# A change to a kernel

A Trainium2 kernel in Tile. Each change is traced through the code before it is run; then its result is given, and at the end why.

## The inputs

From the reference program:

~~~python
kernel_name = 'mk_conv_preact_d1_conv_nchw256_8b64b0'
def setup_inputs(seed: int = 0):
    np.random.seed(seed)
    _w = jnp.asarray
    def _rec_inputs():
        import jax
        import jax.numpy as jnp
        _gk = jax.random.key(seed)
        x = 7.22e-05 + 1 * jax.random.normal(jax.random.fold_in(_gk, 1), (32, 256, 32, 32), jnp.float32)
        return x
    x = _rec_inputs()
    def _L0_conv_setup():
        import jax, jax.numpy as jnp
        import numpy as np
        N_HEADS = 8
        EMBED_C = 256
        OUT_C = 256
        MASK_CENTER = True
        def _to_multihead(t):
            B, C, S = t.shape
            return jnp.transpose(t.reshape(B, N_HEADS, C // N_HEADS, S), (0, 1, 3, 2))
        key = jax.random.key(seed)
        ks = jax.random.split(key, 5)
        B, C, H, W = (32, 256, 32, 32)
        x = jax.random.normal(ks[0], (B, C, H, W), dtype=jnp.float32)
        s = 1.0 / np.sqrt(C)
        q_w = jax.random.normal(ks[1], (EMBED_C, C), dtype=jnp.float32) * s
        q_b = jax.random.normal(ks[2], (EMBED_C,), dtype=jnp.float32) * s
        kv_w = jax.random.normal(ks[3], (EMBED_C + OUT_C, C), dtype=jnp.float32) * s
        kv_b = jax.random.normal(ks[4], (EMBED_C + OUT_C,), dtype=jnp.float32) * s
        return {'x': x, 'q_w': q_w, 'q_b': q_b, 'kv_w': kv_w, 'kv_b': kv_b}
    _L0_conv_all = _L0_conv_setup()
    _L0_conv_in = {k: v for k, v in _L0_conv_all.items() if k in ('q_w', 'q_b', 'kv_w', 'kv_b', )}
    del _L0_conv_all
    return {
        "x": x,
        "L0_conv_q_w": _L0_conv_in["q_w"],
        "L0_conv_q_b": _L0_conv_in["q_b"],
        "L0_conv_kv_w": _L0_conv_in["kv_w"],
        "L0_conv_kv_b": _L0_conv_in["kv_b"],
    }
~~~

## The kernel

This version passes the check below.

~~~python
import math
from contextlib import ExitStack
import concourse.bass as bass
import concourse.tile as tile
from concourse import mybir
from concourse.masks import make_identity
from concourse._compat import with_exitstack
F32 = mybir.dt.float32
I32 = mybir.dt.int32
AF = mybir.ActivationFunctionType
ALU = mybir.AluOpType
AX = mybir.AxisListType
ENG = mybir.EngineType
PSUM = bass.MemoryType.PSUM
P = 128
HD = 32
CPG = 8
HALF = 512
MASKED = -10000.0
LOWEST = -1.0e30
SUM_MIN = 1.0e-20
SUM_MAX = 1.0e20
ROW = 64
LAG = 2
@with_exitstack
def tile_norm_attention_residual(
    ctx: ExitStack,
    tc: tile.TileContext,
    x: bass.AP,
    q_w: bass.AP,
    q_b: bass.AP,
    kv_w: bass.AP,
    kv_b: bass.AP,
    out: bass.AP,
):
    nc = tc.nc
    B, C, H, W = x.shape
    S = H * W
    NG = C // P
    NB = S // P
    NH = S // HALF
    BPH = HALF // P
    SCALE = 1.0 / math.sqrt(HD)
    const = ctx.enter_context(tc.tile_pool(name="const", bufs=1))
    x_in = x.rearrange("b (g p) h w -> b p g (h w)", p=P)
    x_out = out.rearrange("b (g p) h w -> b p g (h w)", p=P)
    ident = const.tile([P, P], F32, name="ident")
    make_identity(nc, ident)
    ones = const.tile([P, 1], F32, name="ones")
    nc.gpsimd.memset(ones, 1.0)
    power = const.tile([P, NG], F32, name="power")
    nc.gpsimd.memset(power, -0.5)
    pick = const.tile([P, HD], F32, name="pick")
    nc.gpsimd.memset(pick, 1.0)
    avg = const.tile([P, P // CPG, CPG], F32, name="avg")
    nc.gpsimd.memset(avg, 1.0 / CPG)
    nc.gpsimd.affine_select(
        out=avg, in_=avg, pattern=[[-CPG, P // CPG], [0, CPG]],
        compare_op=ALU.is_ge, fill=0.0, base=0, channel_multiplier=1,
    )
    nc.gpsimd.affine_select(
        out=avg, in_=avg, pattern=[[CPG, P // CPG], [0, CPG]],
        compare_op=ALU.is_ge, fill=0.0, base=CPG - 1, channel_multiplier=-1,
    )
    avg = avg.rearrange("p a b -> p (a b)")
    in_range = const.tile([P, ROW], F32, name="in_range")
    nc.gpsimd.memset(in_range, 1.0)
    eps = const.tile([P, 1], F32, name="eps")
    nc.gpsimd.memset(eps, 1e-5)
    wT = const.tile([P, NG, 3 * C], F32, name="wT")
    qk_bias = const.tile([P, 2, NG], F32, name="qk_bias")
    v_bias_col = const.tile([P, NG], F32, name="v_bias_col")
    v_bias = const.tile([P, C], F32, name="v_bias")
    def load_weights():
        with tc.tile_pool(name="wload", bufs=3) as wload, tc.tile_pool(name="ps_w", bufs=2, space=PSUM) as ps_w:
            wns = [wload.tile([P, NG, C], F32, tag="wn", name=f"wn_{n}") for n in range(3)]
            for wn, w in zip(wns, (q_w, kv_w[0:C], kv_w[C : 2 * C])):
                nc.scalar.dma_start(out=wn, in_=w.rearrange("(o p) c -> p o c", p=P))
            nc.scalar.dma_start(out=qk_bias[:, 0, :], in_=q_b.rearrange("(g p) -> p g", p=P))
            nc.scalar.dma_start(out=qk_bias[:, 1, :], in_=kv_b[0:C].rearrange("(g p) -> p g", p=P))
            nc.scalar.dma_start(out=v_bias_col, in_=kv_b[C : 2 * C].rearrange("(g p) -> p g", p=P))
            nc.scalar.dma_start(out=v_bias, in_=kv_b[C : 2 * C].rearrange("(o c) -> o c", o=1).broadcast_to([P, C]))
            nc.gpsimd.tensor_scalar_mul(qk_bias[:, 0, :], qk_bias[:, 0, :], SCALE)
            for n, wn in enumerate(wns):
                for cc in range(NG):
                    pt = ps_w.tile([P, C], F32, tag="pt", name=f"wt_{n}_{cc}")
                    for o in range(NG):
                        nc.tensor.transpose(pt[:, o * P : (o + 1) * P], wn[:, o, cc * P : (cc + 1) * P], ident)
                    nc.scalar.copy(wT[:, cc, n * C : (n + 1) * C], pt)
    def unshifted():
        live = {}
        xpool = tc.alloc_tile_pool(name="xpool", bufs=4)
        def load(b):
            live["x", b] = xpool.tile([P, NG, S], F32, tag="x", name=f"x_{b}")
            for g in range(NG):
                nc.sync.dma_start(out=live["x", b][:, g, :], in_=x_in[b, :, g, :])
        for b in range(min(2, B)):
            load(b)
        load_weights()
        work = tc.alloc_tile_pool(name="work", bufs=2)
        qkpool = tc.alloc_tile_pool(name="qkpool", bufs=4)
        epool = tc.alloc_tile_pool(name="epool", bufs=4)
        small = tc.alloc_tile_pool(name="small", bufs=2)
        dram = tc.alloc_tile_pool(name="dram", bufs=2, space=bass.MemoryType.DRAM)
        ps_s = tc.alloc_tile_pool(name="ps_s", bufs=3, space=PSUM)
        ps_o = tc.alloc_tile_pool(name="ps_o", bufs=1, space=PSUM)
        ps_m = tc.alloc_tile_pool(name="ps_m", bufs=1, space=PSUM)
        pools = [xpool, work, qkpool, epool, small, dram, ps_s, ps_o, ps_m]
        def misc(name):
            return ps_m.tile([P, HALF], F32, tag="misc", name=name)
        def product(out, lhsT, rhs, start=True, stop=True):
            for c in range(P // HD):
                part = slice(HD * c, HD * (c + 1))
                nc.tensor.matmul(
                    out[part], lhsT=lhsT[:, part], rhs=rhs, start=start, stop=stop, skip_group_check=True
                )
        def norm_channels(b, g):
            if g == 0:
                live["mv", b] = small.tile([P, NG, 2], F32, tag="mv", name=f"mv_{b}")
            st = small.tile([P, NH, 6], F32, tag="st", name=f"st_{b}_{g}")
            for c in range(NH):
                nc.vector.bn_stats(st[:, c, :], live["x", b][:, g, c * HALF : (c + 1) * HALF])
            nc.vector.bn_aggr(live["mv", b][:, g, :], st)
        def norm_mean(b):
            mv = live["mv", b]
            pm = misc(f"pm_{b}")
            product(pm[:, :NG], avg, mv[:, :, 0])
            mean = small.tile([P, NG], F32, tag="mean", name=f"mean_{b}")
            nc.scalar.copy(mean, pm[:, :NG])
            live["mean", b] = mean
        def norm_deviation(b):
            mv, mean = live["mv", b], live["mean", b]
            dev = small.tile([P, NG], F32, tag="dev", name=f"dev_{b}")
            nc.vector.tensor_sub(dev, mv[:, :, 0], mean)
            nc.vector.tensor_mul(dev, dev, dev)
            nc.vector.tensor_add(dev, dev, mv[:, :, 1])
            live["dev", b] = dev
        def norm_variance(b):
            pv = misc(f"pv_{b}")
            product(pv[:, :NG], avg, live.pop(("dev", b)))
            rstd = small.tile([P, NG], F32, tag="rstd", name=f"rstd_{b}")
            nc.scalar.activation(rstd, pv[:, :NG], AF.Identity, bias=eps)
            live["rstd", b] = rstd
        def norm_rstd(b):
            nc.gpsimd.tensor_tensor(live["rstd", b], live["rstd", b], power, ALU.pow)
        def norm_apply(b, cols):
            if cols.start == 0:
                live["xn", b] = work.tile([P, NG, S], F32, tag="xn", name=f"xn_{b}")
            mean, rstd = live["mean", b], live["rstd", b]
            for g in range(NG):
                nc.vector.tensor_scalar(
                    live["xn", b][:, g, cols], live["x", b][:, g, cols],
                    mean[:, g : g + 1], rstd[:, g : g + 1], ALU.subtract, ALU.mult,
                )
        def project_qk(b, g, n, hf):
            key = ("qk"[n], b, g)
            if hf == 0:
                live[key] = qkpool.tile([P, S], F32, tag="qk"[n], name=f"{'qk'[n]}_{b}_{g}")
            cols = slice(hf * HALF, (hf + 1) * HALF)
            pp = misc(f"pp_{b}_{g}_{n}_{hf}")
            for cc in range(NG):
                product(
                    pp, wT[:, cc, n * C + g * P : n * C + (g + 1) * P], live["xn", b][:, cc, cols],
                    start=cc == 0, stop=cc == NG - 1,
                )
            nc.scalar.activation(
                live[key][:, cols], pp, AF.Identity, bias=qk_bias[:, n, g : g + 1], scale=(SCALE, 1.0)[n],
            )
        def project_v(b, n):
            if n == 0:
                live["v", b] = work.tile([P, NB, C], F32, tag="v", name=f"v_{b}")
            pp = misc(f"ppv_{b}_{n}").rearrange("p (s c) -> p s c", c=C)
            for s in range(2):
                for cc in range(NG):
                    product(
                        pp[:, s, :], live["xn", b][:, cc, (2 * n + s) * P : (2 * n + s + 1) * P],
                        wT[:, cc, 2 * C : 3 * C], start=cc == 0, stop=cc == NG - 1,
                    )
            nc.scalar.copy(live["v", b][:, 2 * n : 2 * n + 2, :], pp)
        def projections(b):
            qk = [[lambda g=g, hf=hf, n=n: project_qk(b, g, n, hf) for n in range(2)] for g in range(NG) for hf in range(NH)]
            v = [lambda n=n: project_v(b, n) for n in range(NB // 2)]
            return qk[0] + v[:1] + qk[1] + v[1:3] + qk[2] + v[3:] + qk[3]
        def blocks(hf, k):
            d = k - hf * BPH
            own = slice(max(d, 0) * P, HALF)
            if d == 1:
                return [(k, own, own), (k + 2, slice(0, P), slice(HALF - P, HALF))]
            return [(k, own, own)]
        def scores(b, g, hf, k):
            q, kk = live["q", b, g], live["k", b, g]
            d = k - hf * BPH
            tag = "e0" if k == 0 else "e"
            e = epool.tile([P, 4, HALF], F32, tag=tag, bufs=2 if k == 0 else None, name=f"{tag}_{b}_{g}_{hf}_{k}")
            pairs = [ps_s.tile([P, 2, HALF], F32, tag="sT", name=f"sT_{b}_{g}_{hf}_{k}_{a}") for a in range(2)]
            for kb, cols, of in blocks(hf, k):
                for j in range(4):
                    rows = slice(HD * j, HD * (j + 1))
                    nc.tensor.matmul(
                        pairs[j // 2][:, j % 2, cols], lhsT=kk[rows, kb * P : (kb + 1) * P],
                        rhs=q[rows, hf * HALF + of.start : hf * HALF + of.stop],
                        start=True, stop=True, skip_group_check=True,
                    )
            c0 = 2 * P if d == 2 else 0
            for a in range(2):
                nc.scalar.activation(e[:, 2 * a : 2 * a + 2, c0:], pairs[a][:, :, c0:], AF.Exp)
            if d >= 0:
                n = 2 if d == 1 else 1
                diagonal = e[:, :, c0 : c0 + n * P].rearrange("p j (n q) -> p j n q", q=P)
                nc.gpsimd.affine_select(
                    out=diagonal, in_=diagonal, pattern=[[0, 4], [0, n], [1, P]],
                    compare_op=ALU.is_gt, fill=0.0, base=0, channel_multiplier=-1,
                )
                if k == 0:
                    nc.gpsimd.memset(e[0:1, :, 0:1], 1.0)
            live["e", b, g, hf, k] = e
        def values(b, g, hf, k):
            last = k == hf * BPH + 2
            e = live.pop(("e", b, g, hf, k))
            if k == 0:
                live["acc"] = ps_o.tile([P, HALF], F32, tag="acc", name=f"acc_{b}_{g}_{hf}")
                live["sum", b, g, hf] = e
            acc, total = live["acc"], live["sum", b, g, hf]
            for kb, cols, of in blocks(hf, k):
                for j in range(4):
                    h = 4 * g + j
                    nc.tensor.matmul(
                        acc[HD * j : HD * (j + 1), of], lhsT=live["v", b][:, kb, h * HD : (h + 1) * HD],
                        rhs=e[:, j, cols], start=k == 0, stop=last, skip_group_check=True,
                    )
                if k:
                    nc.vector.tensor_add(total[:, :, of], total[:, :, of], e[:, :, cols])
            if last:
                if (g, hf) == (0, 0):
                    live["num", b] = work.tile([P, NG, S], F32, tag="num", name=f"num_{b}")
                nc.scalar.copy(live["num", b][:, g, hf * HALF : (hf + 1) * HALF], acc)
        def sums(b, g, hf):
            n = NH * g + hf
            total = live.pop(("sum", b, g, hf))
            pd = misc(f"pd_{b}_{n}")
            for j in range(4):
                nc.tensor.matmul(
                    pd[HD * j : HD * (j + 1), :], lhsT=pick, rhs=total[:, j, :],
                    start=True, stop=True, skip_group_check=True,
                )
            den = small.tile([P, HALF], F32, tag="den", name=f"den_{b}_{n}")
            nc.scalar.copy(den, pd)
            live["pd", b] = pd
            if n == 0:
                live["sums", b] = dram.tile([4, 4, HALF], F32, tag="sums", name=f"sums_{b}")
            nc.sync.dma_start(out=live["sums", b][n], in_=den[::HD, :])
        def spread_rows(t):
            return t.rearrange("n j (r c) -> (n j r) c", c=ROW)
        def gather(b, ns):
            if ns.start == 0:
                live["rows", b] = small.tile([P, ROW], F32, tag="rows", name=f"rows_{b}")
            part = slice(ns.start * HD, ns.stop * HD)
            nc.sync.dma_start(out=live["rows", b][part], in_=spread_rows(live["sums", b])[part])
        def check_sums(b, ns):
            part = slice(ns.start * HD, ns.stop * HD)
            rows, ok = live["rows", b][part], in_range[part]
            nc.vector.scalar_tensor_tensor(ok, rows, SUM_MIN, ok, ALU.is_ge, ALU.mult)
            nc.vector.scalar_tensor_tensor(ok, rows, SUM_MAX, ok, ALU.is_le, ALU.mult)
        def invert(b, ns):
            part = slice(ns.start * HD, ns.stop * HD)
            inv = small.tile([P, ROW], F32, tag="inv", name=f"inv_{b}")
            nc.vector.reciprocal(inv[part], live["rows", b][part])
            live["inv", b] = dram.tile([4, 4, HALF], F32, tag="inv", name=f"inverses_{b}")
            nc.sync.dma_start(out=spread_rows(live["inv", b])[part], in_=inv[part])
            live["rb", b] = work.tile([P, NG, S], F32, tag="rb", name=f"rb_{b}")
            for n in ns:
                g, hf = divmod(n, NH)
                nc.sync.dma_start(
                    out=live["rb", b][:, g, hf * HALF : (hf + 1) * HALF],
                    in_=live["inv", b][n].unsqueeze(1).broadcast_to([4, HD, HALF]),
                )
        def finish(b, n, within=slice(0, HALF)):
            g, hf = divmod(n, NH)
            cols = slice(hf * HALF + within.start, hf * HALF + within.stop)
            num, rb, xt = live["num", b], live["rb", b], live["x", b]
            nc.vector.tensor_mul(rb[:, g, cols], num[:, g, cols], rb[:, g, cols])
            nc.vector.scalar_tensor_tensor(
                rb[:, g, cols], rb[:, g, cols], v_bias_col[:, g : g + 1], xt[:, g, cols], ALU.add, ALU.add
            )
            if cols.start == 0:
                nc.vector.tensor_copy(rb[:, g, 0:1], xt[:, g, 0:1])
            nc.sync.dma_start(out=x_out[b, :, g, cols], in_=rb[:, g, cols])
        def finish_last(b):
            g, hf = NG - 1, NH - 1
            for c in range(2):
                within = slice(c * HALF // 2, (c + 1) * HALF // 2)
                nc.vector.reciprocal(
                    live["rb", b][:, g, hf * HALF + within.start : hf * HALF + within.stop], live["pd", b][:, within]
                )
                finish(b, 3, within)
        per = [(g, hf, k) for g in range(NG) for hf in range(NH) for k in range(hf * BPH + 3)]
        steps = [(b, *s) for b in range(B) for s in per]
        N = len(per)
        at, after = {}, {}
        def when(i, f, where=at):
            where.setdefault(i, []).append(f)
        def prepare(b, whens):
            both = [slice(hf * HALF, (hf + 1) * HALF) for hf in range(NH)]
            for n, f in zip(whens, (
                lambda: norm_channels(b, 0), lambda: norm_channels(b, 1), lambda: norm_mean(b),
                lambda: norm_deviation(b), lambda: norm_variance(b), lambda: norm_rstd(b),
                lambda: norm_apply(b, both[0]), lambda: norm_apply(b, both[1]),
            )):
                if n is None:
                    f()
                else:
                    when(n, f)
        PROJECT = (-6, -5, -3, -2, -1, 1, 4, 5, 7, 8, 9, 11)
        PREPARE = (-36, -35, -30, -29, -20, -19, -18, -18)
        SUMS = LAG + 2
        FINISH = (N + 11, N + 12, N + 14, N + 15)
        every = range(4)
        with tc.manual_schedule(engines={ENG.PE, ENG.Activation, ENG.DVE, ENG.Pool}):
            prepare(0, [None] * 8)
            for n, f in zip((None, None, 0, 0, 1, 1) + PROJECT[6:], projections(0)):
                if n is None:
                    f()
                else:
                    when(n, f)
            if B > 1:
                prepare(1, (None, None, 2, 3, 6, 7, 8, 9))
            for b in range(B):
                first, last = b * N, b == B - 1
                if b >= 1:
                    for n, f in zip(PROJECT, projections(b)):
                        when(first + n, f)
                if b >= 2:
                    when(max(first - 2 * N - 2, 0), lambda b=b: load(b))
                    prepare(b, [first + n for n in PREPARE])
                for s, (g, hf, k) in enumerate(per):
                    if k == hf * BPH + 2:
                        n = first + s + (LAG if last and s == N - 1 else SUMS)
                        when(n, lambda b=b, g=g, hf=hf: sums(b, g, hf), after)
                if not last:
                    when(first + N + 4, lambda b=b: gather(b, every))
                    when(first + N + 6, lambda b=b: check_sums(b, every))
                    when(first + N + 6, lambda b=b: invert(b, every))
                    for n in every:
                        when(first + FINISH[n], lambda b=b, n=n: finish(b, n))
                else:
                    when(first + N - 4, lambda b=b: gather(b, every[:3]), after)
                    when(first + N - 2, lambda b=b: check_sums(b, every[:3]))
                    when(first + N - 2, lambda b=b: invert(b, every[:3]))
                    for n in every[:3]:
                        when(first + N + n - 1, lambda b=b, n=n: finish(b, n))
                    when(first + N + LAG, lambda b=b: gather(b, every[3:]))
                    when(first + N + LAG, lambda b=b: finish_last(b))
                    when(first + N + LAG, lambda b=b: check_sums(b, every[3:]))
            for i in range(max(max(at), max(after), len(steps) + LAG) + 1):
                if i < len(steps):
                    scores(*steps[i])
                for f in at.get(i, ()):
                    f()
                if LAG <= i < len(steps) + LAG:
                    values(*steps[i - LAG])
                for f in after.get(i, ()):
                    f()
            worst = const.tile([P, 1], F32, name="worst")
            nc.vector.tensor_reduce(worst, in_range, AX.X, ALU.min)
            pc = misc("pc")
            nc.tensor.matmul(pc[0:1, 0:1], lhsT=worst, rhs=ones, start=True, stop=True)
            outside = const.tile([1, 1], I32, name="outside")
            nc.vector.tensor_scalar(outside, pc[0:1, 0:1], -1.0, float(P), ALU.mult, ALU.add)
        for p in reversed(pools):
            p.release()
        return outside
    def shifted():
        with ExitStack() as inner:
            pool = inner.enter_context(tc.tile_pool(name="g_pool", bufs=1))
            rows = inner.enter_context(tc.tile_pool(name="g_rows", bufs=2))
            ps_a = inner.enter_context(tc.tile_pool(name="g_ps_a", bufs=2, space=PSUM))
            ps_b = inner.enter_context(tc.tile_pool(name="g_ps_b", bufs=2, space=PSUM))
            ps_c = inner.enter_context(tc.tile_pool(name="g_ps_c", bufs=2, space=PSUM))
            masked_bias = pool.tile([P, 1], F32, name="masked_bias")
            nc.gpsimd.memset(masked_bias, MASKED)
            hidden_i = pool.tile([P, NB], I32, name="hidden_i")
            nc.gpsimd.iota(hidden_i, pattern=[[-P, NB]], base=S, channel_multiplier=-1)
            hidden = pool.tile([P, NB], F32, name="hidden")
            nc.vector.tensor_copy(hidden, hidden_i)
            mask = pool.tile([P, P], F32, name="mask")
            nc.gpsimd.memset(mask, 0.0)
            nc.gpsimd.affine_select(
                out=mask, in_=mask, pattern=[[-1, P]],
                compare_op=ALU.is_gt, fill=LOWEST, base=0, channel_multiplier=1,
            )
            with tc.For_i(0, B, 1) as b:
                xt = pool.tile([P, NG, S], F32, name="g_x")
                nc.sync.dma_start(out=xt, in_=x_in[bass.ds(b, 1)].rearrange("o p g s -> p (o g) s"))
                mv = rows.tile([P, NG, 2], F32, name="g_mv")
                for g in range(NG):
                    st = rows.tile([P, NH, 6], F32, name="g_st")
                    for c in range(NH):
                        nc.vector.bn_stats(st[:, c, :], xt[:, g, c * HALF : (c + 1) * HALF])
                    nc.vector.bn_aggr(mv[:, g, :], st)
                pm = ps_c.tile([P, HALF], F32, tag="c", name="g_pm")
                nc.tensor.matmul(pm[:, :NG], lhsT=avg, rhs=mv[:, :, 0], start=True, stop=True)
                mean = rows.tile([P, NG], F32, name="g_mean")
                nc.vector.tensor_copy(mean, pm[:, :NG])
                dev = rows.tile([P, NG], F32, name="g_dev")
                nc.vector.tensor_sub(dev, mv[:, :, 0], mean)
                nc.vector.tensor_mul(dev, dev, dev)
                nc.vector.tensor_add(dev, dev, mv[:, :, 1])
                pv = ps_c.tile([P, HALF], F32, tag="c", name="g_pv")
                nc.tensor.matmul(pv[:, :NG], lhsT=avg, rhs=dev, start=True, stop=True)
                rstd = rows.tile([P, NG], F32, name="g_rstd")
                nc.vector.tensor_scalar_add(rstd, pv[:, :NG], 1e-5)
                nc.gpsimd.tensor_tensor(rstd, rstd, power, ALU.pow)
                xn = pool.tile([P, NG, S], F32, name="g_xn")
                for g in range(NG):
                    nc.vector.tensor_scalar(
                        xn[:, g, :], xt[:, g, :], mean[:, g : g + 1], rstd[:, g : g + 1], ALU.subtract, ALU.mult
                    )
                v = pool.tile([P, NB, C], F32, name="g_v")
                for k in range(NB):
                    pp = ps_c.tile([P, HALF], F32, tag="c", name="g_ppv")
                    for cc in range(NG):
                        nc.tensor.matmul(
                            pp[:, :C], lhsT=xn[:, cc, k * P : (k + 1) * P], rhs=wT[:, cc, 2 * C : 3 * C],
                            start=cc == 0, stop=cc == NG - 1,
                        )
                    nc.vector.tensor_add(v[:, k, :], pp[:, :C], v_bias)
                y = pool.tile([P, NG, S], F32, name="g_y")
                for g in range(NG):
                    qk = []
                    for n in range(2):
                        t = pool.tile([P, S], F32, name=f"g_{'qk'[n]}")
                        for hf in range(NH):
                            pp = ps_c.tile([P, HALF], F32, tag="c", name="g_pp")
                            for cc in range(NG):
                                nc.tensor.matmul(
                                    pp, lhsT=wT[:, cc, n * C + g * P : n * C + (g + 1) * P],
                                    rhs=xn[:, cc, hf * HALF : (hf + 1) * HALF], start=cc == 0, stop=cc == NG - 1,
                                )
                            nc.scalar.activation(
                                t[:, hf * HALF : (hf + 1) * HALF], pp, AF.Identity,
                                bias=qk_bias[:, n, g : g + 1], scale=(SCALE, 1.0)[n],
                            )
                        qk.append(t)
                    q, kk = qk
                    for i in range(NB):
                        n_k = (i + 1) * P
                        acc = ps_c.tile([P, HALF], F32, tag="c", name="g_acc")
                        for j in range(4):
                            part = slice(HD * j, HD * (j + 1))
                            h = 4 * g + j
                            sc = ps_a.tile([P, S], F32, tag="sc", name="g_sc")
                            for k0 in range(0, n_k, HALF):
                                k1 = min(k0 + HALF, n_k)
                                nc.tensor.matmul(
                                    sc[:, k0:k1], lhsT=q[part, i * P : (i + 1) * P], rhs=kk[part, k0:k1],
                                    start=True, stop=True,
                                )
                            diagonal = sc[:, i * P : n_k]
                            nc.vector.tensor_add(diagonal, diagonal, mask)
                            shift = rows.tile([P, 1], F32, name="g_shift")
                            nc.vector.tensor_reduce(shift, sc[:, :n_k], AX.X, ALU.max)
                            nc.vector.tensor_scalar(shift, shift, -1.0, -MASKED, ALU.mult, ALU.min)
                            rest = rows.tile([P, 1], F32, name="g_rest")
                            nc.scalar.activation(rest, shift, AF.Exp, bias=masked_bias)
                            nc.vector.tensor_mul(rest, rest, hidden[:, i : i + 1])
                            e = rows.tile([P, S], F32, name="g_e")
                            total = rows.tile([P, 1], F32, name="g_total")
                            nc.scalar.activation(e[:, :n_k], sc[:, :n_k], AF.Exp, bias=shift, accum_out=total)
                            nc.vector.tensor_add(total, total, rest)
                            nc.vector.reciprocal(total, total)
                            nc.vector.tensor_scalar(e[:, :n_k], e[:, :n_k], total, None, ALU.mult)
                            eT = rows.tile([P, NB, P], F32, name="g_eT")
                            for k in range(i + 1):
                                pt = ps_b.tile([P, P], F32, tag="pt", name="g_pt")
                                nc.tensor.transpose(pt, e[:, k * P : (k + 1) * P], ident)
                                nc.vector.tensor_copy(eT[:, k, :], pt)
                            for k in range(i + 1):
                                nc.tensor.matmul(
                                    acc[part, :P], lhsT=v[:, k, h * HD : (h + 1) * HD], rhs=eT[:, k, :],
                                    start=k == 0, stop=k == i, skip_group_check=True,
                                )
                        cols = slice(i * P, n_k)
                        nc.vector.tensor_add(y[:, g, cols], xt[:, g, cols], acc[:, :P])
                nc.sync.dma_start(out=x_out[bass.ds(b, 1)].rearrange("o p g s -> p (o g) s"), in_=y)
    outside = unshifted()
    again = nc.values_load(outside[0:1, 0:1], min_val=0, max_val=P)
    with tc.If(again > 0):
        shifted()
_INS = ["x", "L0_conv_q_w", "L0_conv_q_b", "L0_conv_kv_w", "L0_conv_kv_b"]
def kernel(**inputs):
    import numpy as _np
    import concourse.bacc as _bacc
    import concourse.tile as _tile
    from concourse import mybir as _mybir
    from concourse.bass_utils import run_bass_kernel_spmd as _run
    nc = _bacc.Bacc("TRN2", target_bir_lowering=False, num_devices=1)
    arrays, args = {}, []
    for name in _INS:
        a = _np.ascontiguousarray(inputs[name])
        arrays[f"in_{name}_dram"] = a
        args.append(nc.dram_tensor(f"in_{name}_dram", a.shape, _mybir.dt.from_np(a.dtype), kind="ExternalInput").ap())
    shape = inputs["x"].shape
    args.append(nc.dram_tensor("out_0_dram", shape, _mybir.dt.float32, kind="ExternalOutput").ap())
    with _tile.TileContext(nc) as tc:
        tile_norm_attention_residual(tc, *args)
    r = _run(nc, [arrays], core_ids=[0])
    return r.results[0]["out_0_dram"]
~~~

## The check

Each version is built for the chip and then run in the instruction-level simulator with its race detector on. The run must end, and the outputs must be finite and agree with the reference within bounds. A version can fail by a data race, a semaphore race, a deadlock, NaN or inf, wrong values, a read of memory that it has not written, or a refusal by the build. The simulator fills memory that was never written with NaN and refuses most reads of bytes that still belong to an earlier tile. Tile gives a tile its slot at its first write; tiles of one tag take their slots in the order in which the code first writes them, while other ready work may be reordered; a deadlock over slots is found when the kernel is built. The race detector takes semaphore waits and drains, with what follows from them, as order. Queue order serves between TensorE's matmuls and transposes, except in the row-tile case below; on another engine it does not order a compute instruction's write after an earlier compute instruction's read, whatever the distance. It also counts as data races, when nothing orders them, two engines on one PSUM bank and 32-partition quadrant, reads included; two matmuls from different row tiles of one tiling mode into one bank and quadrant; and two Pool instructions in which different Q7 cores both read or both write the same 16 partitions, the cores being counted from each operand's start partition. A wait on an engine's compute instruction covers its earlier compute instructions. Most reads of SBUF or PSUM bytes last written under another tensor's name are refused, padding included.

## Change 1, to the kernel above

~~~diff
--- before.py
+++ after.py
@@ -20,8 +20,8 @@
 LOWEST = -1.0e30
 SUM_MIN = 1.0e-20
 SUM_MAX = 1.0e20
+HALFBANK = HALF // 2
 ROW = 64
-LAG = 2
 @with_exitstack
 def tile_norm_attention_residual(
     ctx: ExitStack,
@@ -89,6 +89,7 @@
                     nc.scalar.copy(wT[:, cc, n * C : (n + 1) * C], pt)
     def unshifted():
         live = {}
+        bank_free = tc.alloc_semaphore("bank_free")
         xpool = tc.alloc_tile_pool(name="xpool", bufs=4)
         def load(b):
             live["x", b] = xpool.tile([P, NG, S], F32, tag="x", name=f"x_{b}")
@@ -98,8 +99,8 @@
             load(b)
         load_weights()
         work = tc.alloc_tile_pool(name="work", bufs=2)
-        qkpool = tc.alloc_tile_pool(name="qkpool", bufs=4)
-        epool = tc.alloc_tile_pool(name="epool", bufs=4)
+        qkpool = tc.alloc_tile_pool(name="qkpool", bufs=3)
+        epool = tc.alloc_tile_pool(name="epool", bufs=3)
         small = tc.alloc_tile_pool(name="small", bufs=2)
         dram = tc.alloc_tile_pool(name="dram", bufs=2, space=bass.MemoryType.DRAM)
         ps_s = tc.alloc_tile_pool(name="ps_s", bufs=3, space=PSUM)
@@ -181,54 +182,87 @@
             qk = [[lambda g=g, hf=hf, n=n: project_qk(b, g, n, hf) for n in range(2)] for g in range(NG) for hf in range(NH)]
             v = [lambda n=n: project_v(b, n) for n in range(NB // 2)]
             return qk[0] + v[:1] + qk[1] + v[1:3] + qk[2] + v[3:] + qk[3]
-        def blocks(hf, k):
+        def piece(g, hf, k, part=None):
             d = k - hf * BPH
-            own = slice(max(d, 0) * P, HALF)
             if d == 1:
-                return [(k, own, own), (k + 2, slice(0, P), slice(HALF - P, HALF))]
-            return [(k, own, own)]
-        def scores(b, g, hf, k):
-            q, kk = live["q", b, g], live["k", b, g]
-            d = k - hf * BPH
-            tag = "e0" if k == 0 else "e"
-            e = epool.tile([P, 4, HALF], F32, tag=tag, bufs=2 if k == 0 else None, name=f"{tag}_{b}_{g}_{hf}_{k}")
-            pairs = [ps_s.tile([P, 2, HALF], F32, tag="sT", name=f"sT_{b}_{g}_{hf}_{k}_{a}") for a in range(2)]
-            for kb, cols, of in blocks(hf, k):
-                for j in range(4):
-                    rows = slice(HD * j, HD * (j + 1))
-                    nc.tensor.matmul(
-                        pairs[j // 2][:, j % 2, cols], lhsT=kk[rows, kb * P : (kb + 1) * P],
-                        rhs=q[rows, hf * HALF + of.start : hf * HALF + of.stop],
-                        start=True, stop=True, skip_group_check=True,
-                    )
-            c0 = 2 * P if d == 2 else 0
+                blocks = [(k, slice(P, HALF), slice(P, HALF)), (k + 2, slice(0, P), slice(3 * P, HALF))]
+            elif d == 2:
+                blocks = [(k, slice(0, HALFBANK), slice(HALFBANK, HALF))]
+            elif part is not None:
+                blocks = [(k, slice(0, HALFBANK), slice(part * HALFBANK, (part + 1) * HALFBANK))]
+            else:
+                blocks = [(k, slice(0, HALF), slice(0, HALF))]
+            return g, hf, k, part, tuple(blocks)
+        def scores_of(pc, pair, j, name):
+            b, (g, hf, k, part, blocks) = pc
+            rows = slice(HD * j, HD * (j + 1))
+            for kb, cols, of in blocks:
+                ins = nc.tensor.matmul(
+                    pair[:, cols], lhsT=live["k", b, g][rows, kb * P : (kb + 1) * P],
+                    rhs=live["q", b, g][rows, hf * HALF + of.start : hf * HALF + of.stop],
+                    start=True, stop=True, skip_group_check=True,
+                )
+            return ins
+        def mask(pc, e):
+            g, hf, k, part, blocks = pc
+            if k < hf * BPH:
+                return
+            n = len(blocks)
+            diagonal = e[:, :, : n * P].rearrange("p j (n q) -> p j n q", q=P)
+            nc.gpsimd.affine_select(
+                out=diagonal, in_=diagonal, pattern=[[0, 4], [0, n], [1, P]],
+                compare_op=ALU.is_gt, fill=0.0, base=0, channel_multiplier=-1,
+            )
+            if k == 0:
+                nc.gpsimd.memset(e[0:1, :, 0:1], 1.0)
+        def scores(b, full, half):
+            tag = "e0" if full[2] == 0 else "e"
+            name = f"{b}_{full[0]}_{full[1]}_{full[2]}"
+            e = epool.tile([P, 4, HALF], F32, tag=tag, name=f"{tag}_{name}")
+            eh = epool.tile([P, 4, HALFBANK], F32, tag="eh", bufs=4, name=f"eh_{name}")
+            pairs = [ps_s.tile([P, 2, HALF], F32, tag="sT", name=f"sT_{name}_{a}") for a in range(3)]
+            short = pairs[2].rearrange("p bank (n q) -> p bank n q", n=2)
+            first = [scores_of((b, half), short[:, j % 2, 1, :], j, name) for j in (2, 3)]
+            for j in range(4):
+                scores_of((b, full), pairs[j // 2][:, j % 2, :], j, name)
+            for ins in first:
+                ins.then_inc(bank_free, 1)
+                tc.no_tile_sem_insts.add(ins.ins.name)
+            live["free"] = live.get("free", 0) + len(first)
+            wait = nc.tensor.wait_ge(bank_free, live["free"])
+            for ins in first:
+                tc.declare_no_dep(wait.ins, ins.ins, reason="the semaphore orders them")
+            for j in range(2):
+                lo = scores_of((b, half), short[:, j, 0, :], j, name)
+                for ins in first:
+                    tc.declare_no_dep(lo.ins, ins.ins, reason="the semaphore orders them")
             for a in range(2):
-                nc.scalar.activation(e[:, 2 * a : 2 * a + 2, c0:], pairs[a][:, :, c0:], AF.Exp)
-            if d >= 0:
-                n = 2 if d == 1 else 1
-                diagonal = e[:, :, c0 : c0 + n * P].rearrange("p j (n q) -> p j n q", q=P)
-                nc.gpsimd.affine_select(
-                    out=diagonal, in_=diagonal, pattern=[[0, 4], [0, n], [1, P]],
-                    compare_op=ALU.is_gt, fill=0.0, base=0, channel_multiplier=-1,
-                )
-                if k == 0:
-                    nc.gpsimd.memset(e[0:1, :, 0:1], 1.0)
-            live["e", b, g, hf, k] = e
-        def values(b, g, hf, k):
-            last = k == hf * BPH + 2
-            e = live.pop(("e", b, g, hf, k))
-            if k == 0:
+                nc.scalar.activation(e[:, 2 * a : 2 * a + 2, :], pairs[a], AF.Exp)
+            exp = nc.scalar.activation(eh.rearrange("p (n bank) q -> p bank n q", n=2), short, AF.Exp)
+            for ins in first:
+                tc.add_to_no_dep_group(f"first_{name}", ins.ins)
+                tc.add_to_no_dep_group("first", ins.ins)
+            tc.declare_no_dep(exp.ins, group=f"first_{name}", reason="through the last two products")
+            tc.declare_fence(exp.ins, group=f"first_{name}")
+            mask(full, e)
+            mask(half, eh)
+            live["e", b, full], live["e", b, half] = e, eh
+        def values(b, pc):
+            g, hf, k, part, blocks = pc
+            first, last = k == 0, k == hf * BPH + (1 if hf == 0 else 2)
+            e = live.pop(("e", b, pc))
+            if first:
                 live["acc"] = ps_o.tile([P, HALF], F32, tag="acc", name=f"acc_{b}_{g}_{hf}")
                 live["sum", b, g, hf] = e
             acc, total = live["acc"], live["sum", b, g, hf]
-            for kb, cols, of in blocks(hf, k):
+            for kb, cols, of in blocks:
                 for j in range(4):
                     h = 4 * g + j
                     nc.tensor.matmul(
                         acc[HD * j : HD * (j + 1), of], lhsT=live["v", b][:, kb, h * HD : (h + 1) * HD],
-                        rhs=e[:, j, cols], start=k == 0, stop=last, skip_group_check=True,
+                        rhs=e[:, j, cols], start=first, stop=last, skip_group_check=True,
                     )
-                if k:
+                if not first:
                     nc.vector.tensor_add(total[:, :, of], total[:, :, of], e[:, :, cols])
             if last:
                 if (g, hf) == (0, 0):
@@ -293,9 +327,19 @@
                     live["rb", b][:, g, hf * HALF + within.start : hf * HALF + within.stop], live["pd", b][:, within]
                 )
                 finish(b, 3, within)
-        per = [(g, hf, k) for g in range(NG) for hf in range(NH) for k in range(hf * BPH + 3)]
-        steps = [(b, *s) for b in range(B) for s in per]
-        N = len(per)
+        visits, products = [], []
+        for g in range(NG):
+            f = [[piece(g, 0, k) for k in range(3)], [piece(g, 1, k) for k in range(7)]]
+            h = {(k, n): piece(g, 1, k, n) for k in (1, 2) for n in range(2)}
+            visits += [
+                (f[0][0], f[0][2]), (f[0][1], h[1, 0]), (f[1][0], h[1, 1]),
+                (f[1][3], h[2, 0]), (f[1][4], h[2, 1]), (f[1][5], f[1][6]),
+            ]
+            products += [
+                (f[0][0], f[0][2]), (f[0][1],), (f[1][0], h[1, 0], h[1, 1]),
+                (f[1][3], h[2, 0]), (f[1][4], h[2, 1]), (f[1][5], f[1][6]),
+            ]
+        N = len(visits)
         at, after = {}, {}
         def when(i, f, where=at):
             where.setdefault(i, []).append(f)
@@ -309,57 +353,59 @@
                 if n is None:
                     f()
                 else:
-                    when(n, f)
-        PROJECT = (-6, -5, -3, -2, -1, 1, 4, 5, 7, 8, 9, 11)
-        PREPARE = (-36, -35, -30, -29, -20, -19, -18, -18)
-        SUMS = LAG + 2
-        FINISH = (N + 11, N + 12, N + 14, N + 15)
+                    when(n, f, after)
+        PROJECT = (-4, -3, -2, -1, 0, 1, 2, 3, 4, 5, 6, 7)
+        PREPARE = (-22, -21, -20, -19, -18, -16, -11, -11)
+        SUMS = (3, 7, 9, 13)
+        FINISH = (N + 7, N + 7, N + 8, N + 9)
         every = range(4)
         with tc.manual_schedule(engines={ENG.PE, ENG.Activation, ENG.DVE, ENG.Pool}):
             prepare(0, [None] * 8)
-            for n, f in zip((None, None, 0, 0, 1, 1) + PROJECT[6:], projections(0)):
+            units = projections(0)
+            for n, f in zip((None, None, 0, 0, 0, 1) + PROJECT[6:], units[:2] + units[4:5] + units[2:4] + units[5:]):
                 if n is None:
                     f()
                 else:
                     when(n, f)
             if B > 1:
-                prepare(1, (None, None, 2, 3, 6, 7, 8, 9))
+                prepare(1, (None, None, 0, 1, 2, 3, 3, 3))
             for b in range(B):
                 first, last = b * N, b == B - 1
                 if b >= 1:
                     for n, f in zip(PROJECT, projections(b)):
                         when(first + n, f)
                 if b >= 2:
-                    when(max(first - 2 * N - 2, 0), lambda b=b: load(b))
+                    when(max(first - 2 * N - 1, 0), lambda b=b: load(b))
                     prepare(b, [first + n for n in PREPARE])
-                for s, (g, hf, k) in enumerate(per):
-                    if k == hf * BPH + 2:
-                        n = first + s + (LAG if last and s == N - 1 else SUMS)
-                        when(n, lambda b=b, g=g, hf=hf: sums(b, g, hf), after)
+                for n in every:
+                    v = first + (N if last and n == 3 else SUMS[n])
+                    when(v, lambda b=b, n=n: sums(b, *divmod(n, NH)), after)
                 if not last:
-                    when(first + N + 4, lambda b=b: gather(b, every))
-                    when(first + N + 6, lambda b=b: check_sums(b, every))
-                    when(first + N + 6, lambda b=b: invert(b, every))
+                    when(first + N + 2, lambda b=b: gather(b, every))
+                    when(first + N + 4, lambda b=b: check_sums(b, every))
+                    when(first + N + 4, lambda b=b: invert(b, every))
                     for n in every:
-                        when(first + FINISH[n], lambda b=b, n=n: finish(b, n))
+                        when(first + FINISH[n], lambda b=b, n=n: finish(b, n), after)
                 else:
-                    when(first + N - 4, lambda b=b: gather(b, every[:3]), after)
-                    when(first + N - 2, lambda b=b: check_sums(b, every[:3]))
-                    when(first + N - 2, lambda b=b: invert(b, every[:3]))
+                    when(first + N - 2, lambda b=b: gather(b, every[:3]))
+                    when(first + N - 1, lambda b=b: check_sums(b, every[:3]))
+                    when(first + N - 1, lambda b=b: invert(b, every[:3]))
                     for n in every[:3]:
-                        when(first + N + n - 1, lambda b=b, n=n: finish(b, n))
-                    when(first + N + LAG, lambda b=b: gather(b, every[3:]))
-                    when(first + N + LAG, lambda b=b: finish_last(b))
-                    when(first + N + LAG, lambda b=b: check_sums(b, every[3:]))
-            for i in range(max(max(at), max(after), len(steps) + LAG) + 1):
-                if i < len(steps):
-                    scores(*steps[i])
-                for f in at.get(i, ()):
+                        when(first + N, lambda b=b, n=n: finish(b, n), after)
+                    when(first + N, lambda b=b: gather(b, every[3:]), after)
+                    when(first + N, lambda b=b: finish_last(b), after)
+                    when(first + N, lambda b=b: check_sums(b, every[3:]), after)
+            for i in range(B * N + 1):
+                if i < B * N:
+                    scores(i // N, *visits[i % N])
+                for f in at.pop(i, ()):
                     f()
-                if LAG <= i < len(steps) + LAG:
-                    values(*steps[i - LAG])
-                for f in after.get(i, ()):
+                if i:
+                    for pc in products[(i - 1) % N]:
+                        values((i - 1) // N, pc)
+                for f in after.pop(i, ()):
                     f()
+            assert not at and not after
             worst = const.tile([P, 1], F32, name="worst")
             nc.vector.tensor_reduce(worst, in_range, AX.X, ALU.min)
             pc = misc("pc")
@@ -368,6 +414,9 @@
             nc.vector.tensor_scalar(outside, pc[0:1, 0:1], -1.0, float(P), ALU.mult, ALU.add)
         for p in reversed(pools):
             p.release()
+        for ins in nc.cur_bb.bb.instructions:
+            if "TilePoolBoundary op=release" in ins.concise():
+                tc.declare_no_dep(ins, group="first", reason="exponentials behind them are waited for")
         return outside
     def shifted():
         with ExitStack() as inner:
~~~

### Trace

1. Hunks in order.
 - Constants: `HALFBANK = 256` is added and `LAG` removed.
 - `bank_free` semaphore is allocated.
 - Pools: `qkpool` 4 to 3, `epool` 4 to 3. Tag "e0" loses `bufs=2` and gets 3. New tag "eh" has 4.
 - `piece`, `scores_of`, `mask` replace `blocks`. `scores` now handles a full and a half piece over three "sT" pairs, with manual semaphore and waived dependencies.
 - `values` takes a piece, and `last` becomes k=1 for hf=0 and k=6 for hf=1.
 - `visits`/`products` give N = 12. All schedule offsets change, many to `after`. The loop runs to `B*N` and asserts empty tables.
 - Pool-release instructions get `declare_no_dep` on group "first".

2. Coverage of attention. For hf=0: f00 covers q 0:512 with k-block 0; f02 covers q 256:512 with block 2; f01 covers q 128:512 with block 1 and q 384:512 with block 3. That is causal and complete. For hf=1: block 0 full, blocks 1 and 2 in halves part 0 and 1, block 3 full, 4 full with diagonal, 5 from 128, 7 for the last 128, 6 for 256:512. Complete.

3. Masks. With d=0, n=1 and the diagonal is columns 0:128. With d=1, columns 0:128 hold block k+2 against q 384:512 and 128:256 hold block k against q 128:256, so n=2 masks both diagonals. With d=2, column 0 is q 256, diagonal 0:128. h pieces have k<4 and return. The memset stays on f00 only, starting at partition 0 like the select.

4. Head placement in the short pair. `short` is [P,2,2,256]. Heads 2,3 go to bank 0,1 upper half; heads 0,1 to bank 0,1 lower half. The output view `(n bank)` gives head = 2n+bank, so n=1, bank=0 is head 2. Consistent. Every column of all six banks is written before the exponentials. The later `start=True` clears written bits only, not data, as the Trainium skill's PSUM page states, so heads 2,3 survive in the bank.

5. Do heads 2 and 0, different row tiles, meet in short bank 0? `first` writes it from row tile 64, `lo` from row tile 0. Between them stands `nc.tensor.wait_ge(bank_free, live["free"])`. Increments are attached to the matmuls, hence fire on completion. Visit 0: 0+2, wait 2. Visit 1: wait 4. Visit 383: wait 768. Both increments of a visit are required, and the next visit's come behind the wait in PE order, which `manual_schedule` keeps. No other increment can satisfy the wait. Full products use one head per bank.

6. The exponential drops its edge to `first`. It still depends on both `lo` products, which follow the wait, which follows completion of `first`. Ordered.

7. Slot reuse of "sT": 3 slots × 2 banks, plus acc 1 and misc 1, is 8 banks. Each visit takes all three in first-write order short, pair 0, pair 1. Next visit's writes need the previous exponentials, issued earlier on ACT; row tiles of the old and new tile are separated by that wait. No cycle: ACT's exponentials of visit i depend only on PE's scores(i) and older slots.

8. Could q/k slots be overwritten under a `first` read, whose Tile increment is suppressed? With k-block 6, rows 64:128, `first` is the only reader of those bytes. The slot returns three allocations later; by then ACT has waited on many later PE products, all behind the `bank_free` wait. How the builder assigns a wait for such an instruction is not printed; the memory order itself holds.

9. Projections for b≥1, units at -4..7: q00 -4, k00 -3, v0 -2, q01 -1, k01 0, v1 1, v2 2, q10 3, k10 4, v3 5, q11 6, k11 7. Visit 0 needs q,k hf0: ready. Visit 1 needs q hf1: ready at -1. Visit 4 needs k-block 4: ready at 0. Products[0] at i=1 needs v-block 2: v1 runs in `at[1]`, before `values`. Products[5] at i=6 needs v-blocks 5,6,7: v3 at 5. Visit 7 needs q11: at 6. Visit 10 needs k11: at 7. For b=0 the reordered list puts k01, v0, q01 at 0, before visit 1, and v1 at 1: all before products[0].

10. Acc and flags. Products[0..1] are hf=0, start on f00 over 512 columns, stop on f01. Products[2..5] are hf=1, stop on f16. h10, visited at 1, is popped at i=3; the key exists. One acc slot is freed by the ACT copy before the next k=0 product.

11. Sums at 3, 7, 9, 13 against final products at i=2, 6, 8, 12: later in every case; the last image's n=3 uses after[12], inserted for a point after `values`. e0 lives: 0..3, 2..7, 6..9, 8..13, next at 12: at most two, of three slots. eh: h10 with its two successors gives 3 of 4. "e": at most two of 3.

12. Normalisation and x. Load at first-25; x of b-4 finishes at first-27. Statistics at -22, mean -20, deviation -19, variance -18, rstd -16, apply -11, projection -4. For b=2: load 0, statistics after 2. xn of b-2 ended at first-17. b=1 applies in after[3], projections begin at 8.

13. Tail. Gather after sums: 14 against 13. Invert 16, finishes 19,19,20,21. num_{b-2} ends at first-3 before num_b at first+2. For the last image: gather at[10] after sums 9, invert at[11], then after[12] runs sums(3), finish 0..2, gather(3), `finish_last`, check. `pd` of n=3 is still the live misc tile. Largest key is 384, loop reaches 384, so the assert holds; smallest is 0.

14. Space: x 32K, work 64K, qk 24K, e 24K, e0 24K, eh 16K = 184K, const about 9K, small under 6K: about 199K against about 208K. Fits.

15. Python: the key `live["e", b, full]` holds slices, which hash only from Python 3.12. The interpreter is not shown, so this stays a residual risk. The `no_dep`/`fence` calls are also not printed.

16. Weighing: no fault appears in the printed lines. The riskiest access is `lo` into the bank of `first`, closed by the `wait_ge(bank_free, ...)` line. Remaining doubt lies in the unseen builder calls and slice hashing. The forecast is a pass.

Verdict before the run: it passes the check (chance of passing: 77 in 100).

### Result

The version passed the check. It also gave the right result on a Trainium2 chip.

## Why change 1 passed

A near version failed with a data race:

~~~text
PsumBankConflict: PSUM bank conflict (core 0): PE WRITE(sT_0_0_0_0_2_226) and the earlier PE WRITE(sT_0_0_0_0_2_226) both use PSUM bank 0, partitions 0-31, and nothing orders them: the earlier instruction is PE instruction #37 and engine PE is only synchronized with PE instructions through #36. PSUM collision: two Tensor Engine matmuls from different row tiles (stationary operands at SBUF partitions 64 and 0, tiling mode 32x128) write the same PSUM bank quadrant (partitions 0-127 and 0-127) without ordering. The PE array runs different row tiles of one tiling mode concurrently; on trn2 this is NRT error 1004 (PSUM_COLLISION) at 4 or more fp32 columns per matmul and silently wrong sums at 1-2 [cut]
~~~

From that version to this one (the hunks that bear on the fault; one other is left out):

~~~diff
--- before.py
+++ after.py
@@ -90,4 +90,5 @@
     def unshifted():
         live = {}
+        bank_free = tc.alloc_semaphore("bank_free")
         xpool = tc.alloc_tile_pool(name="xpool", bufs=4)
         def load(b):
@@ -225,14 +226,23 @@
             for j in range(4):
                 scores_of((b, full), pairs[j // 2][:, j % 2, :], j, name)
+            for ins in first:
+                ins.then_inc(bank_free, 1)
+                tc.no_tile_sem_insts.add(ins.ins.name)
+            live["free"] = live.get("free", 0) + len(first)
+            wait = nc.tensor.wait_ge(bank_free, live["free"])
+            for ins in first:
+                tc.declare_no_dep(wait.ins, ins.ins, reason="the semaphore orders them")
             for j in range(2):
-                ins = scores_of((b, half), short[:, j, 0, :], j, name)
-                tc.add_manual_dep(
-                    ins.ins, first[j].ins.name,
-                    mybir.DependencyInfo(mybir.DependencyClass.Sync, mybir.DependencyReason.DATA),
-                    reason="one row tile at a time writes a bank",
-                )
+                lo = scores_of((b, half), short[:, j, 0, :], j, name)
+                for ins in first:
+                    tc.declare_no_dep(lo.ins, ins.ins, reason="the semaphore orders them")
             for a in range(2):
                 nc.scalar.activation(e[:, 2 * a : 2 * a + 2, :], pairs[a], AF.Exp)
-            nc.scalar.activation(eh.rearrange("p (n bank) q -> p bank n q", n=2), short, AF.Exp)
+            exp = nc.scalar.activation(eh.rearrange("p (n bank) q -> p bank n q", n=2), short, AF.Exp)
+            for ins in first:
+                tc.add_to_no_dep_group(f"first_{name}", ins.ins)
+                tc.add_to_no_dep_group("first", ins.ins)
+            tc.declare_no_dep(exp.ins, group=f"first_{name}", reason="through the last two products")
+            tc.declare_fence(exp.ins, group=f"first_{name}")
             mask(full, e)
             mask(half, eh)
~~~

The tightest place is the shared bank in `scores`. `first` writes heads 2 and 3 into the upper halves of `short`. `lo` then writes heads 0 and 1 into the lower halves of the same banks, so row tiles 64 and 0 meet in one bank, and 96 and 32 in the other.

The near version asked for order with `tc.add_manual_dep(... DependencyClass.Sync ...)` from each low product to `first[j]`. Its message shows that no effective wait resulted: PE instruction #37 came first, and PE was synchronized only through #36. It names stationary partitions 64 and 0 in bank 0, which fit head 2 and then head 0. Why the edge produced no wait is not printed.

This version replaces the edge with `ins.then_inc(bank_free, 1)` on both `first` products and `nc.tensor.wait_ge(bank_free, live["free"])` before `lo`. The counts are 2 at visit 0, 4 at visit 1 and 768 at visit 383, so each wait needs every increment issued so far.

The deciding rule is in the message and in the Trainium skill's PSUM page: writes from different row tiles of one tiling mode into one bank and quadrant need ordering by software. That page also says that an increment on the matmul itself fires at completion. The exponential may drop its edge to `first`, because it waits for `lo`, which stands behind the wait.

The trace in hindsight. The forecast was right. Steps 5 and 6 decided it: two increments per visit, a running count, `lo` behind the wait and the exponential behind `lo`. Recounted and matching: 384 visits, a last wait of 768, eight PSUM banks, the projection and sums offsets, the largest key 384, and about 199K of SBUF. The result settles step 15's doubt over slices as dictionary keys: the build ran through them. It also shows that the waivers and the fence were accepted and left no race that the detector reports. Steps 8 and 15 touched builder behaviour that is not printed, and both said so.

To carry over. When matmuls from different row tiles of one tiling mode are packed into one PSUM bank and quadrant, look for an explicit drain between them or a real wait on the completion of the earlier ones, with a count that needs all of them. Then check that every consumer whose edge to them was waived stands behind that wait or drain.
